# Decoder layer: earlier issue of the residual and context loads at the mixer's end, with a separate semaphore for the residual

A Trainium2 kernel in raw Bass, reviewed for correctness before it was run.

## The reference

~~~python
import numpy as np
import jax
import jax.numpy as jnp
def _softmax(x, axis=-1):
    return jax.nn.softmax(x, axis=axis)
def _gelu(x):
    return jax.nn.gelu(x, approximate=True)
def _silu(x):
    return jax.nn.silu(x)
def _sigmoid(x):
    return jax.nn.sigmoid(x)
def _layernorm(x, axis=-1, eps=1e-05):
    m = jnp.mean(x, axis=axis, keepdims=True)
    v = jnp.var(x, axis=axis, keepdims=True)
    return (x - m) / jnp.sqrt(v + eps)
def _scatter_add(tgt, idx, src, axis=0):
    return tgt.at[idx].add(src)
def _segment_sum(src, seg, n):
    return jax.ops.segment_sum(src, seg, n)
kernel_name = 'mk_decoder_postln_d1_seqx_r8_3e6045'
def setup_inputs(seed: int=0):
    np.random.seed(seed)
    _w = jnp.asarray
    def _rec_inputs():
        import jax
        import jax.numpy as jnp
        _rk = jax.random.key(seed)
        x = -0.000125 + 0.9999 * jax.random.normal(jax.random.fold_in(_rk, 1), (4, 256, 256), jnp.float32)
        _lenS = 256 - jax.random.randint(jax.random.fold_in(_rk, 7), (4,), 0, max(1, 256 // 4) + 1, jnp.int32)
        _lenS2 = 256 - jax.random.randint(jax.random.fold_in(_rk, 8), (4,), 0, max(1, 256 // 4) + 1, jnp.int32)
        itok_BxS_13_99985 = jax.random.randint(jax.random.fold_in(_rk, 11), (4, 256), 13, 99986, jnp.int32)
        _ctx_2048P = jax.random.normal(jax.random.fold_in(_rk, 12), (4, 16, 256), jnp.float32)
        _ctx_2048c = jax.random.dirichlet(jax.random.fold_in(_rk, 512), 0.3 * jnp.ones((16,), jnp.float32), (4, 256))
        _ctx_2048t = jnp.einsum('bsk,bkd->bsd', _ctx_2048c, _ctx_2048P)
        _ctx_2048t = _ctx_2048t * jax.lax.rsqrt(jnp.mean(jnp.square(_ctx_2048t)) + 1e-12) * 0.953939
        ctx_2048 = 6.82029e-06 + 0.0200006 * (_ctx_2048t + 0.3 * jax.random.normal(jax.random.fold_in(_rk, 612), (4, 256, 256), jnp.float32))
        return (x, itok_BxS_13_99985, ctx_2048)
    x, itok_BxS_13_99985, ctx_2048 = _rec_inputs()
    def _L0_attn_setup():
        import jax, jax.numpy as jnp
        import numpy as np
        DIM, H, P, N = (256, 32, 64, 128)
        K = 4
        def _causal_conv(u, w):
            T = u.shape[1]
            up = jnp.pad(u, ((0, 0), (K - 1, 0), (0, 0), (0, 0)))
            out = jnp.zeros_like(u)
            for k in range(K):
                out = out + up[:, k:k + T] * w[:, :, k]
            return out
        key = jax.random.key(seed)
        ks = jax.random.split(key, 8)
        proj_dim = 2 * H * P + 2 * H * N + H
        x = jax.random.normal(ks[0], (2, 256, DIM), dtype=jnp.float32)
        Win = jax.random.normal(ks[1], (proj_dim, DIM), dtype=jnp.float32) * 0.02
        Wout = jax.random.normal(ks[2], (DIM, H * P), dtype=jnp.float32) * 0.02
        A_log = jnp.linspace(-3.0, -1.0, H, dtype=jnp.float32)
        dt_bias = jnp.zeros((H,), dtype=jnp.float32)
        conv_w_x = jax.random.normal(ks[3], (H, P, K), dtype=jnp.float32) * 0.1
        conv_w_b = jax.random.normal(ks[4], (H, N, K), dtype=jnp.float32) * 0.1
        conv_w_c = jax.random.normal(ks[5], (H, N, K), dtype=jnp.float32) * 0.1
        return {'x': x, 'Win': Win, 'Wout': Wout, 'A_log': A_log, 'dt_bias': dt_bias, 'conv_w_x': conv_w_x, 'conv_w_b': conv_w_b, 'conv_w_c': conv_w_c}
    _L0_attn_all = _L0_attn_setup()
    _L0_attn_in = {k: v for k, v in _L0_attn_all.items() if k in ('Win', 'Wout', 'A_log', 'dt_bias', 'conv_w_x', 'conv_w_b', 'conv_w_c')}
    del _L0_attn_all
    def _L0_xattn_setup():
        import jax, jax.numpy as jnp
        import numpy as np
        B, S, D = (4, 512, 256)
        E = 4
        F = 1024 // E
        VOCAB = 12500
        key = jax.random.key(seed)
        k1, k2, k3, k4, k5 = jax.random.split(key, 5)
        hidden_states = jax.random.normal(k1, (B, S, D), dtype=jnp.float32)
        token_ids = jax.random.randint(k2, (B, S), 0, VOCAB, dtype=jnp.int64)
        Wg = jax.random.normal(k3, (E, F, D), dtype=jnp.float32) * 0.02
        Wu = jax.random.normal(k4, (E, F, D), dtype=jnp.float32) * 0.02
        Wd = jax.random.normal(k5, (E, D, F), dtype=jnp.float32) * 0.02
        return {'hidden_states': hidden_states, 'token_ids': token_ids, 'Wg': Wg, 'Wu': Wu, 'Wd': Wd}
    _L0_xattn_all = _L0_xattn_setup()
    _L0_xattn_in = {k: v for k, v in _L0_xattn_all.items() if k in ()}
    del _L0_xattn_all
    def _L0_ffn_setup():
        import jax, jax.numpy as jnp
        import numpy as np
        E = 16
        K = 2
        D = 256
        F = 176
        B, S = (4, 256)
        def _swiglu(x, wg, wu, wd):
            return jax.nn.silu(x @ wg.T) * (x @ wu.T) @ wd.T
        key = jax.random.key(seed)
        ks = jax.random.split(key, 8)
        sc = 0.02
        return {'x': jax.random.normal(ks[0], (B, S, D), jnp.float32), 'gate_w': jax.random.normal(ks[1], (E, D), jnp.float32) * sc, 'w_gate': jax.random.normal(ks[2], (E, F, D), jnp.float32) * sc, 'w_up': jax.random.normal(ks[3], (E, F, D), jnp.float32) * sc, 'w_down': jax.random.normal(ks[4], (E, D, F), jnp.float32) * sc, 'sw_gate': jax.random.normal(ks[5], (F, D), jnp.float32) * sc, 'sw_up': jax.random.normal(ks[6], (F, D), jnp.float32) * sc, 'sw_down': jax.random.normal(ks[7], (D, F), jnp.float32) * sc, 'expert_bias': jnp.zeros((E,), jnp.float32)}
    _L0_ffn_all = _L0_ffn_setup()
    _L0_ffn_in = {k: v for k, v in _L0_ffn_all.items() if k in ('gate_w', 'w_gate', 'w_up', 'w_down', 'sw_gate', 'sw_up', 'sw_down', 'expert_bias')}
    del _L0_ffn_all
    return {'x': x, 'itok_BxS_13_99985': itok_BxS_13_99985, 'ctx_2048': ctx_2048, 'L0_attn_Win': _L0_attn_in['Win'], 'L0_attn_Wout': _L0_attn_in['Wout'], 'L0_attn_A_log': _L0_attn_in['A_log'], 'L0_attn_dt_bias': _L0_attn_in['dt_bias'], 'L0_attn_conv_w_x': _L0_attn_in['conv_w_x'], 'L0_attn_conv_w_b': _L0_attn_in['conv_w_b'], 'L0_attn_conv_w_c': _L0_attn_in['conv_w_c'], 'L0_ffn_gate_w': _L0_ffn_in['gate_w'], 'L0_ffn_w_gate': _L0_ffn_in['w_gate'], 'L0_ffn_w_up': _L0_ffn_in['w_up'], 'L0_ffn_w_down': _L0_ffn_in['w_down'], 'L0_ffn_sw_gate': _L0_ffn_in['sw_gate'], 'L0_ffn_sw_up': _L0_ffn_in['sw_up'], 'L0_ffn_sw_down': _L0_ffn_in['sw_down'], 'L0_ffn_expert_bias': _L0_ffn_in['expert_bias']}
def reference(x, itok_BxS_13_99985, ctx_2048, L0_attn_Win, L0_attn_Wout, L0_attn_A_log, L0_attn_dt_bias, L0_attn_conv_w_x, L0_attn_conv_w_b, L0_attn_conv_w_c, L0_ffn_gate_w, L0_ffn_w_gate, L0_ffn_w_up, L0_ffn_w_down, L0_ffn_sw_gate, L0_ffn_sw_up, L0_ffn_sw_down, L0_ffn_expert_bias):
    import jax
    import jax.numpy as jnp
    def _L0_attn_ref(x, Win, Wout, A_log, dt_bias, conv_w_x, conv_w_b, conv_w_c):
        import jax, jax.numpy as jnp
        import numpy as np
        DIM, H, P, N = (256, 32, 64, 128)
        K = 4
        def _causal_conv(u, w):
            T = u.shape[1]
            up = jnp.pad(u, ((0, 0), (K - 1, 0), (0, 0), (0, 0)))
            out = jnp.zeros_like(u)
            for k in range(K):
                out = out + up[:, k:k + T] * w[:, :, k]
            return out
        B, T, _ = x.shape
        proj = x @ Win.T
        x_ssm = proj[..., :H * P].reshape(B, T, H, P)
        z = proj[..., H * P:2 * H * P].reshape(B, T, H, P)
        Bm = proj[..., 2 * H * P:2 * H * P + H * N].reshape(B, T, H, N)
        Cm = proj[..., 2 * H * P + H * N:2 * H * P + 2 * H * N].reshape(B, T, H, N)
        dt_raw = proj[..., 2 * H * P + 2 * H * N:]
        dt = jax.nn.softplus(dt_raw + dt_bias)
        xc = jax.nn.silu(_causal_conv(x_ssm, conv_w_x))
        Bc = jax.nn.silu(_causal_conv(Bm, conv_w_b))
        Cc = jax.nn.silu(_causal_conv(Cm, conv_w_c))
        A = -jnp.exp(A_log)
        decay = jnp.exp(dt * A)
        dtx = dt[..., None] * xc
        def step(h, inp):
            dec_t, dtx_t, B_t, C_t = inp
            h = dec_t[..., None, None] * h + dtx_t[..., None] * B_t[:, :, None, :]
            y = jnp.einsum('bhpn,bhn->bhp', h, C_t)
            return (h, y)
        h0 = jnp.zeros((B, H, P, N), dtype=x.dtype)
        xs = (jnp.moveaxis(decay, 1, 0), jnp.moveaxis(dtx, 1, 0), jnp.moveaxis(Bc, 1, 0), jnp.moveaxis(Cc, 1, 0))
        _, ys = jax.lax.scan(step, h0, xs)
        y = jnp.moveaxis(ys, 0, 1)
        y = y * jax.lax.rsqrt(jnp.mean(y * y, axis=-1, keepdims=True) + 1e-06)
        y = y * jax.nn.silu(z)
        return y.reshape(B, T, H * P) @ Wout.T
    def _L0_xattn_ref(hidden_states, token_ids, Wg, Wu, Wd):
        import jax, jax.numpy as jnp
        import numpy as np
        B, S, D = (4, 512, 256)
        E = 4
        F = 1024 // E
        VOCAB = 12500
        tokens_per_expert = VOCAB // E
        tid = jnp.clip(token_ids, 0, VOCAB - 1)
        expert_ids = jnp.minimum(tid // tokens_per_expert, E - 1)
        out = jnp.zeros_like(hidden_states)
        for e in range(E):
            g = jax.nn.silu(jnp.einsum('bsd,fd->bsf', hidden_states, Wg[e]))
            u = jnp.einsum('bsd,fd->bsf', hidden_states, Wu[e])
            y = jnp.einsum('bsf,df->bsd', g * u, Wd[e])
            out = jnp.where((expert_ids == e)[..., None], y, out)
        return out
    def _L0_ffn_ref(x, gate_w, w_gate, w_up, w_down, sw_gate, sw_up, sw_down, expert_bias):
        import jax, jax.numpy as jnp
        import numpy as np
        E = 16
        K = 2
        D = 256
        F = 176
        B, S = (4, 256)
        def _swiglu(x, wg, wu, wd):
            return jax.nn.silu(x @ wg.T) * (x @ wu.T) @ wd.T
        b, s, d = x.shape
        flat = x.reshape(-1, d)
        logits = flat @ gate_w.T
        probs = jax.nn.softmax(logits, axis=-1)
        biased = logits + expert_bias
        _, top_idx = jax.lax.top_k(biased, K)
        top_w = jnp.take_along_axis(probs, top_idx, axis=-1)
        top_w = top_w / jnp.sum(top_w, axis=-1, keepdims=True)
        combine = jnp.sum(jax.nn.one_hot(top_idx, E, dtype=flat.dtype) * top_w[..., None], axis=1)
        out = jnp.zeros_like(flat)
        for e in range(E):
            out = out + combine[:, e:e + 1] * _swiglu(flat, w_gate[e], w_up[e], w_down[e])
        out = out + _swiglu(flat, sw_gate, sw_up, sw_down)
        return out.reshape(b, s, d)
    x = _layernorm(x + _L0_attn_ref(x, L0_attn_Win, L0_attn_Wout, L0_attn_A_log, L0_attn_dt_bias, L0_attn_conv_w_x, L0_attn_conv_w_b, L0_attn_conv_w_c), axis=-1)
    x = _layernorm(x + _L0_xattn_ref(x, itok_BxS_13_99985, ctx_2048, ctx_2048, ctx_2048), axis=-1)
    x = _layernorm(x + _L0_ffn_ref(x, L0_ffn_gate_w, L0_ffn_w_gate, L0_ffn_w_up, L0_ffn_w_down, L0_ffn_sw_gate, L0_ffn_sw_up, L0_ffn_sw_down, L0_ffn_expert_bias), axis=-1)
    return x
_drawn_inputs = setup_inputs
def setup_inputs(seed=0):
    import zlib
    import numpy as np
    out = dict(_drawn_inputs(seed))
    spreads = {'L0_attn_dt_bias': (0.0, 0.8), 'L0_ffn_expert_bias': (0.0, 0.8)}
    factors = {'L0_ffn_gate_w': 6.203,
     'L0_ffn_w_gate': 5.742,
     'L0_ffn_w_up': 5.654,
     'L0_ffn_w_down': 5.648,
     'L0_ffn_sw_gate': 4.119,
     'L0_ffn_sw_up': 4.064,
     'L0_ffn_sw_down': 4.09}
    for name, (base, spread) in spreads.items():
        noise = np.random.default_rng([zlib.crc32(name.encode()), seed]).standard_normal(out[name].shape)
        drawn = base * np.exp(spread * noise) if base else spread * noise
        out[name] = jnp.asarray(drawn.astype(out[name].dtype))
    for name, factor in factors.items():
        out[name] = (out[name] * factor).astype(out[name].dtype)
    return out
~~~

## The kernel before

This version passed the check below.

Parts that the change does not touch are left out, as marked.

~~~python
import concourse.bass as bass
from concourse import mybir
from contextlib import ExitStack
F32 = mybir.dt.float32
F32R = mybir.dt.float32r
BF16 = mybir.dt.bfloat16
I32 = mybir.dt.int32
ALU = mybir.AluOpType
ACT = mybir.ActivationFunctionType
AX = mybir.AxisListType
P = 128
NB, T, D = 4, 256, 256
NT = NB * T
TB = NT // P
KD = D // P
H, HP, N, TAPS = 32, 64, 128, 4
NPAIR = H // 2
NTILE = 6
NCONV = NTILE - 1
PW = NTILE * P
RAWW = KD * PW + NCONV * TAPS
TAPS_OF = [[(slice(h, h + 1), s) for h in (0, 1) for s in (1, 2, 3)] if m == 0 else
           [(slice(0, 2), 1), (slice(0, 2), 2), (slice(0, 1), 3), (slice(1, 2), 3)] for m in range(NCONV)]
TAP_AT = [sum(len(t) for t in TAPS_OF[:m]) for m in range(NCONV + 1)]
TAP_N = TAP_AT[NCONV]
UNITS = 2 * NB
SC = T + P
EX = 4
VOCAB = 12500
TPE = VOCAB // EX
NE, FF = 16, 176
FT = FF - P
UP = 64
GU = ((0, P), (P, 2 * P), (2 * P, 2 * P + UP + FT))
GW = GU[2][1]
ME = NE + 1
RW = KD * GW + 2 * D
NEG = -1.0e30
PAD = -3.0e38
HIT = 3.0e38
LN_EPS = 1e-5
RMS_EPS = 1e-6
def build_layer(nc, xT, x, winT, wdtT, a_log, dt_bias, woutT, ids, ctxT, gateT, ebias, wexp, out):
    comb_dram = nc.dram_tensor("comb_scratch", (NE, NT), F32, kind="Internal").ap()
    cum_dram = nc.dram_tensor("cum_scratch", (H, NT), F32, kind="Internal").ap()
    with ExitStack() as ctx:
        def sb(name, shape, dt=F32):
            return ctx.enter_context(nc.sbuf_tensor(name, shape, dt))
        def sem(name):
            return ctx.enter_context(nc.semaphore(name))
        ps = ctx.enter_context(nc.psum_tensor("ps", [P, 8, 512], F32))
# ... lines 52 to 76 left out
        with ExitStack() as mixer:
            w_hi, w_lo, decay = (mixer.enter_context(nc.sbuf_tensor(name, shape, dt)) for name, shape, dt in
# ... lines 79 to 86 left out
        conv_f = conv[:, :, :, :].rearrange("p a b t -> p (a b t)")
        at = [0]
        def carve(n):
            at[0] += n
            return conv_f[:, at[0] - n:at[0]]
        x_tok = carve(TB * D).rearrange("p (b d) -> p b d", b=TB)
        x1 = carve(TB * D).rearrange("p (b d) -> p b d", b=TB)
        x2 = x_tok
        x1T = carve(KD * NT).rearrange("p (k t) -> p k t", k=KD)
        ctx_w = carve(EX * KD * D).rearrange("p (e k f) -> p e k f", e=EX, k=KD)
        xm = w_raw[:, :, 0:KD * 512].rearrange("p r (k t) -> p r k t", k=KD)
        emask = carve(EX * NT // 2).bitcast(BF16).rearrange("p (e t) -> p e t", e=EX)
        gm = [t.rearrange("p e (k t) -> p e k t", k=KD) for t in
              (y_all[:, 0:4, :], cum_b[:, :, :, :].rearrange("p a b t -> p (a b) t"))]
        g_sb = y_all[:, 4, :].rearrange("p (k t) -> p k t", k=KD)
        sg_sb = y_all[:, 5, :].rearrange("p (k t) -> p k t", k=KD)
        x2T = y_all[:, 6:8, :]
        exp_raw = y_all[:, 8:12, :].rearrange("p a t -> p (a t)")[:, 0:2 * RW].rearrange("p (r w) -> p r w", r=2)
        gate_w = y_all[:, 12, 0:KD * NE].rearrange("p (k e) -> p k e", k=KD)
        eb_sb = y_all[:, 12, 64:64 + NE]
        r0 = y_all[:, 13, :]
        NBI = NE + 6
        biased = r0[:, 0:TB * NBI].rearrange("p (b e) -> p b e", b=TB)
        taken = r0[:, 256:256 + TB * NBI].rearrange("p (b e) -> p b e", b=TB)
        top8 = r0[:, 512:512 + TB * 8].rearrange("p (b e) -> p b e", b=TB)
        logit = r0[:, 640:640 + TB * NE].rearrange("p (b e) -> p b e", b=TB)
        ew = r0[:, 768:768 + TB * NE].rearrange("p (b e) -> p b e", b=TB)
        lmax = r0[:, 900:900 + TB]
        lsum = r0[:, 908:908 + TB]
        lrec = r0[:, 916:916 + TB]
        comb = y_all[:, 14, 0:NE * TB].rearrange("p (e b) -> p e b", e=NE)
        comb_t = y_all[:, 14, 256:256 + NE * TB]
        h_a = y_all[:, 0, :].rearrange("p (r t) -> p r t", r=2)
        h_b = y_all[:, 1, :].rearrange("p (r t) -> p r t", r=2)
        comb_b = y_all[:, 2:4, :]
        ln_r = xs[:, 0:4, :].rearrange("p (r a) d -> p r (a d)", r=2)
        ids_sb = z_gate[:, 0, :].bitcast(I32)
        ge_b = z_gate[:, 1, :].bitcast(BF16)[:, 0:NT]
        w_hi_f, w_lo_f = (t[:, :, :].rearrange("p a w -> p (a w)") for t in (w_hi, w_lo))
        e_hi, e_lo = (t[:, 0:2 * RW].rearrange("p (r w) -> p r w", r=2) for t in (w_hi_f, w_lo_f))
        a_hi = [h_r[:, 0, :], w_hi_f[:, 2 * RW:2 * RW + 512]]
        a_lo = [h_r[:, 1, :], w_lo_f[:, 2 * RW:2 * RW + 512]]
        names = ("ld_x ld_c z_const st_cum d_x d_dt a_dt s_dt s_dtT d_dtT "
                 "w_split u_done p_arg s_done xt_done y_done ms_done "
                 "a_copy a_z a_silu a_decay a_sq a_ln a_rs "
                 "v_tap v_xs v_m v_yz v_y "
                 "ld_wo ld_late ln_st "
                 "p_mask v_xm h_done a_sg v_g v_gm "
                 "o0 o1 o2 r0 r1 r2 s0 s1 s2 l0 l1 l2 q0 q1 q2 n0 n1 n2 t0 t1 a_t0 a_t1 v_t1 "
                 "lg_done v_rt a_el v_comb p_ex p_tail gu_done a_s v_t v_w a_hi v_lo s_ct v_ct st_comb dn_done st_out")
        S = {n: sem(n) for n in names.split()}
        ld_w = [sem("ld_w0"), sem("ld_w1")]
        ld_cum = [sem("ld_cum0"), sem("ld_cum1")]
        ld_ex = [sem("ld_ex0"), sem("ld_ex1")]
        ld_cb = [sem("ld_cb0"), sem("ld_cb1")]
        block = ctx.enter_context(nc.Block())
        def ge(e, s, value):
            if not (isinstance(value, int) and value <= 0):
                e.wait_ge(s, value)
        def steps(e, step, after_first=None):
            step(0, 0, True, False, False)
            if after_first:
                after_first()
            step(1, 1, True, True, False)
            with e.Fori(0, (NPAIR - 2) // 2) as k:
                step(k * 2 + 2, 0, True, True, True)
                step(k * 2 + 3, 1, True, True, True)
            step(NPAIR, 0, False, True, True)
            step(NPAIR + 1, 1, False, False, True)
        def half_read(n, f):
            if f >= 2 * NCONV:
                return S["a_z"], n * 2 + (f - 2 * NCONV) + 1
            m, h = f // 2, f % 2
            return S["v_tap"], n * TAP_N + TAP_AT[m] + 1 + [
                i for i, (on, s) in enumerate(TAPS_OF[m]) if s == TAPS - 1 and on.start == h][0]
        def t1_bank(b):
            return 6 if b == TB - 2 else 2 + b % 2
        def hidden_read(j, t):
            return (S["a_s"], j * 2 + 1) if t == 0 else (S["v_t"], j * 2 + t)
        def experts(e, step):
            step(0, 0, True)
            step(1, 1, False)
            with e.Fori(0, (ME - 3) // 2) as k:
                step(k * 2 + 2, 0, False)
                step(k * 2 + 3, 1, False)
            step(ME - 1, 0, False)
        cols = [(b * T, b * T + P) for b in range(NB)]
        def o1_bank(b):
            return (0, 1, 4, 5)[b % 4]
        @block.sync
        def _(sp):
            sp.dma_start(xT_raw, xT.rearrange("(k p) t -> p k t", p=P)).then_inc(S["ld_x"], 16)
            sp.dma_start(wdt, wdtT.rearrange("(k p) h -> p k h", p=P)).then_inc(S["ld_c"], 16)
            sp.dma_start(head_c[:, 0:1], dt_bias.rearrange("(h o) -> h o", o=1)).then_inc(S["ld_c"], 16)
            sp.dma_start(head_c[:, 1:2], a_log.rearrange("(h o) -> h o", o=1)).then_inc(S["ld_c"], 16)
            def load_pair(n, par):
                sp.dma_start(w_raw[:, par, :], winT[bass.ds(n, 1)].rearrange("a p w -> p (a w)")
                             ).then_inc(ld_w[par], 16)
            def load_cum(n, par):
                row = cum_dram[bass.ds(2 * n, 2), :].rearrange("(o h) t -> o h t", o=1)
                sp.dma_start(cum_b[:, par, :, :], row.broadcast_to([P, 2, NT])).then_inc(ld_cum[par], 16)
            load_pair(0, 0)
            load_pair(1, 1)
            sp.wait_ge(S["d_dt"], 3)
            sp.dma_start(cum_dram, dt_cum).then_inc(S["st_cum"], 16)
            sp.wait_ge(S["st_cum"], 16)
            load_cum(0, 0)
            load_cum(1, 1)
            with sp.Fori(0, (NPAIR - 2) // 2) as k:
                for par in range(2):
                    n = k * 2 + par
                    ge(sp, S["v_tap"], n * TAP_N + TAP_N)
                    load_pair(n + 2, par)
                    ge(sp, S["p_arg"], n * 3 * NB + 3 * NB)
                    load_cum(n + 2, par)
            sp.wait_ge(S["u_done"], NPAIR * 2 * NTILE)
            sp.dma_start(wo_sb[:, :, :], woutT.rearrange("(i p) d -> p i d", p=P)).then_inc(S["ld_wo"], 16)
            sp.wait_ge(S["v_m"], NPAIR * UNITS)
            sp.wait_ge(S["s_done"], NPAIR * UNITS)
            sp.wait_ge(S["v_xs"], 2 * NPAIR)
            sp.wait_ge(S["xt_done"], 2 * NPAIR)
            sp.wait_ge(S["v_y"], 2 * NPAIR)
            sp.dma_start(x_tok, x.rearrange("(b p) d -> p b d", p=P)).then_inc(S["ld_late"], 16)
            sp.dma_start(ids_sb, ids.rearrange("(o t) -> o t", o=1).broadcast_to([P, NT])
                         ).then_inc(S["ld_late"], 16)
            sp.dma_start(ctx_w, ctxT.rearrange("e (k p) f -> p e k f", p=P)).then_inc(S["ld_late"], 16)
            sp.wait_ge(S["o0"], TB)
            sp.dma_start(gate_w, gateT.rearrange("(k p) e -> p k e", p=P)).then_inc(S["ld_late"], 16)
            sp.dma_start(eb_sb, ebias.rearrange("(o e) -> o e", o=1).broadcast_to([P, NE])
                         ).then_inc(S["ld_late"], 16)
            def load_expert(n, par):
                sp.dma_start(exp_raw[:, par, :], wexp[bass.ds(n, 1)].rearrange("a p w -> p (a w)")
                             ).then_inc(ld_ex[par], 16)
            load_expert(0, 0)
            load_expert(1, 1)
            def next_expert(n, par):
                ge(sp, S["p_ex"], n * 2 + 2)
                load_expert(n + 2, par)
            def load_comb(n, par):
                sp.dma_start(comb_b[:, par, :], comb_dram[bass.ds(n - 1, 1), :].broadcast_to([P, NT])
                             ).then_inc(ld_cb[par], 16)
            next_expert(0, 0)
            sp.wait_ge(S["v_ct"], 1)
            sp.dma_start(comb_dram.rearrange("e (b t) -> (e b) t", b=TB), comb_t).then_inc(S["st_comb"], 16)
            sp.wait_ge(S["st_comb"], 16)
            load_comb(1, 1)
            load_comb(2, 0)
            with sp.Fori(0, (ME - 3) // 2) as k:
                for par in (1, 0):
                    n = k * 2 + 2 - par
                    next_expert(n, par)
                    ge(sp, S["v_w"], n * 4)
                    load_comb(n + 2, par)
            for b in range(TB):
                sp.wait_ge(S["n2"], b + 1)
                sp.dma_start(out[b * P:(b + 1) * P, :], x1[:, b, :]).then_inc(S["st_out"], 16)
            sp.wait_ge(S["st_out"], 16 * TB)
        @block.gpsimd
        def _(pool):
            made = [0]
            def link(ins):
                made[0] += 1
                ins.then_inc(S["z_const"], 1)
                pool.wait_ge(S["z_const"], made[0])
            link(pool.memset(zero[:, :], 0.0))
            link(pool.memset(ident[:, :], 0.0))
            link(pool.memset(one[:, :], 1.0))
            link(pool.affine_select(out=ident[:, :], in_=ident[:, :], compare_op=ALU.not_equal, fill=1.0,
                                    base=0, pattern=[[-1, P]], channel_multiplier=1))
            link(pool.memset(mean_w[:, :], 0.0))
            link(pool.memset(mean_w[0:HP, 0:HP], 1.0 / HP))
            link(pool.memset(mean_w[HP:P, HP:P], 1.0 / HP))
# ... lines 259 to 271 left out
                                   ).then_inc(S["w_split"], 1)
            def log_decay(q, qp, b):
                if b == 0:
                    pool.wait_ge(ld_cum[qp], q * 8 + (16 if qp == 0 else 8))
                if not (isinstance(q, int) and q < 1 and b < 2):
                    ge(pool, S["v_m"], q * UNITS + 2 * b - 2)
                for j, (c, t) in enumerate(((0, T), (T, SC))):
                    pool.tensor_tensor(decay[:, 2 * (b % 2):2 * (b % 2) + 2, c:t],
                                       cum_b[:, qp, :, b * T + j * P:(b + 1) * T],
                                       cum_tok[:, 2 * b + j, bass.ds(q * 2, 2)].unsqueeze(2)
                                       .broadcast_to([P, 2, t - c]), ALU.subtract).then_inc(S["p_arg"], 1)
                ge(pool, S["p_arg"], q * 12 + 3 * b + 2)
                diag = decay[:, 2 * (b % 2):2 * (b % 2) + 2, :].rearrange("p h (j t) -> p h j t", t=P)[:, :, 0:3:2, :]
                pool.tensor_tensor(diag, diag, mask[:, :].unsqueeze(1).unsqueeze(1).broadcast_to([P, 2, 2, P]),
                                   ALU.add).then_inc(S["p_arg"], 1)
            def norm(p, pp, g):
                ge(pool, S["a_rs"], p * 2 + g + 1)
                ge(pool, S["v_yz"], p * 2 + g + 1)
                h = slice(g * 512, (g + 1) * 512)
                dst = y_all[:, bass.ds(p, 1), h].rearrange("p a t -> p (a t)")
                pool.tensor_tensor(dst, z_gate[:, pp, h], y_rs[:, g, :], ALU.mult).then_inc(S["v_y"], 1)
            def step(n, par, split_next, mid, tail):
                if mid:
                    log_decay(n - 1, 1 - par, 0)
                    log_decay(n - 1, 1 - par, 1)
                if split_next:
                    split(n + 1, 1 - par)
                if tail:
                    norm(n - 2, par, 0)
                if mid:
                    log_decay(n - 1, 1 - par, 2)
                    log_decay(n - 1, 1 - par, 3)
                if tail:
                    norm(n - 2, par, 1)
            pool.wait_ge(S["w_split"], 2)
            split(1, 1)
            pool.wait_ge(S["st_cum"], 16)
            pool.wait_ge(S["d_dtT"], 1)
            step(1, 1, True, True, False)
            with pool.Fori(0, (NPAIR - 4) // 2) as k:
                step(k * 2 + 2, 0, True, True, True)
                step(k * 2 + 3, 1, True, True, True)
            step(NPAIR - 2, 0, True, True, True)
            step(NPAIR - 1, 1, False, True, True)
            step(NPAIR, 0, False, True, True)
            step(NPAIR + 1, 1, False, False, True)
            pool.wait_ge(S["ld_late"], 48)
            mk = [0]
            def mlink(ins):
                mk[0] += 1
                ins.then_inc(S["p_mask"], 1)
                pool.wait_ge(S["p_mask"], mk[0])
            mlink(pool.tensor_scalar(emask[:, 0, :], ids_sb, float(TPE), None, ALU.is_lt))
            mlink(pool.tensor_scalar(emask[:, 1, :], ids_sb, float(TPE), None, ALU.is_ge))
            mlink(pool.tensor_scalar(ge_b, ids_sb, float(2 * TPE), None, ALU.is_ge))
            mlink(pool.tensor_scalar(emask[:, 3, :], ids_sb, float(3 * TPE), None, ALU.is_ge))
            mlink(pool.tensor_tensor(emask[:, 1, :], emask[:, 1, :], ge_b, ALU.subtract))
            mlink(pool.tensor_tensor(emask[:, 2, :], ge_b, emask[:, 3, :], ALU.subtract))
            def split_expert(n, par, first=False):
                pool.wait_ge(ld_ex[par], n * 8 + (16 if par == 0 else 8))
                if not (isinstance(n, int) and n < 2):
                    ge(pool, S["dn_done"], (n - 1) * TB)
                raw = exp_raw[:, par, :]
                pool.tensor_tensor(e_hi[:, par, :], raw, zero[:, :].broadcast_to([P, RW]), ALU.add).then_inc(S["p_ex"], 1)
                ge(pool, S["p_ex"], n * 2 + 1)
                pool.tensor_tensor(e_lo[:, par, :], raw, e_hi[:, par, :].bitcast(F32), ALU.subtract
                                   ).then_inc(S["p_ex"], 1)
            pool.wait_ge(S["u_done"], 12 * NPAIR)
            gap = h_tail[32:UP, :, :].rearrange("p r t -> p (r t)")
            z = zero[32:UP, :].broadcast_to([UP - 32, 1024])
            pool.tensor_tensor(gap, z, z, ALU.add).then_inc(S["p_tail"], 1)
            pool.wait_ge(S["p_tail"], 1)
            experts(pool, split_expert)
        @block.tensor
        def _(pe):
            pe.wait_ge(S["ld_x"], 16)
            pe.wait_ge(S["ld_c"], 48)
            for hf in range(2):
                for k in range(KD):
                    mm = pe.matmul(ps[0:H, 4 + hf, :], wdt[:, k, :], xT_raw[:, k, hf * 512:(hf + 1) * 512],
                                   start=(k == 0), stop=(k == KD - 1))
            mm.then_inc(S["s_dt"], 1)
            def turn_dt():
                pe.wait_ge(S["d_dt"], 3)
                pe.wait_ge(S["z_const"], 9)
                for i, src in enumerate((dt_l, dt_cum)):
                    for b in range(TB):
                        mm = pe.transpose(ps[:, 4 + i, b * H:(b + 1) * H], src[:, b * P:(b + 1) * P],
                                          ident[0:H, 0:H])
                mm.then_inc(S["s_dtT"], 1)
                pe.wait_ge(S["d_dtT"], 1)
            def out_project(b, first, end):
                if first == 0:
                    pe.wait_ge(S["ld_wo"], 16)
                    pe.wait_ge(S["v_y"], 2 * NPAIR - 2)
                if end == NPAIR:
# ... lines 368 to 417 left out
                    pe.matmul(y, xs[:, 2 * b, ch], scores[:, u % 2, 0:T], start=True, stop=False,
                              skip_group_check=True)
                    pe.matmul(y[:, P:T], xs[:, 2 * b + 1, ch], scores[:, u % 2, T:SC], start=False, stop=True,
                              skip_group_check=True).then_inc(S["y_done"], 1)
                def mean_square(p, g):
                    ge(pe, S["a_sq"], p * 2 + g + 1)
                    ge(pe, S["v_yz"], p * 2 + g + 1)
                    pe.matmul(ps[:, 6 + g, :], mean_w[:, :], y_sq[:, :], start=True, stop=True
                              ).then_inc(S["ms_done"], 1)
                if front:
                    ge(pe, S["w_split"], n * 2 + 2)
                    if isinstance(n, int) and n == 0:
                        pe.wait_ge(S["d_x"], 2)
                for j in range(2 * NTILE):
                    if front:
                        project(j)
                    if tail and j == 0:
                        mix(r, 7)
                        mean_square(r, 0)
                        if isinstance(n, int) and n == NPAIR + 1:
                            pe.wait_ge(S["a_z"], 2 * NPAIR)
                            out_project(0, 0, NPAIR - 1)
                    if mid and j < 2:
                        x_to_tokens(j)
                    if mid and 3 <= j < 3 + UNITS:
                        score(j - 3)
                    if mid and 4 <= j < 3 + UNITS:
                        mix(q, j - 4)
                    if tail and j == 3:
                        mean_square(r, 1)
            steps(pe, step, turn_dt)
            def turn(b, n_sem, a_sem, t_sem, src, bank):
                pe.wait_ge(n_sem, b + 1)
                if b >= 2:
                    pe.wait_ge(a_sem, b - 1)
                for k in range(KD):
                    mm = pe.transpose(ps[:, bank, k * P:(k + 1) * P], src[:, b, k * P:(k + 1) * P],
                                      ident[:, :])
                mm.then_inc(t_sem, 1)
            out_project(1, 0, NPAIR - 1)
            for b in range(TB):
                if b >= 2:
                    ge(pe, S["r0"], b - 1)
                out_project(b, NPAIR - 1 if b < 2 else 0, NPAIR)
                if b >= 2:
                    turn(b - 2, S["n0"], S["a_t0"], S["t0"], x1, 2 + b % 2)
            pe.wait_ge(S["ld_late"], 48)
            for hf in range(2):
                for e in range(EX):
                    pe.wait_ge(S["v_xm"], hf * EX + e + 1)
                    for m in range(2):
                        for k in range(KD):
                            mm = pe.matmul(ps[:, 4 + 2 * hf + m, :], ctx_w[:, e, k, m * P:(m + 1) * P],
                                           xm[:, e % 2, k, :], start=(e == 0 and k == 0),
                                           stop=(e == EX - 1 and k == KD - 1))
                    mm.then_inc(S["h_done"], 1)
                if hf == 0:
                    for b in (TB - 2, TB - 1):
                        turn(b, S["n0"], S["a_t0"], S["t0"], x1, 2 + b % 2)
            def router(b):
                pe.wait_ge(S["a_t1"], b + 1)
                for k in range(KD):
                    mm = pe.matmul(ps[:, 7, b * NE:(b + 1) * NE], x2T[:, k, b * P:(b + 1) * P], gate_w[:, k, :],
                                   start=(k == 0), stop=(k == KD - 1))
                mm.then_inc(S["lg_done"], 1)
            pe.wait_ge(S["ld_late"], 80)
            for b in range(TB):
                pe.wait_ge(S["v_gm"], (b // 4) * EX + EX)
                if b >= 4:
                    pe.wait_ge(S["r1"], b - 3)
                else:
                    pe.wait_ge(S["v_g"], 1)
                for e in range(EX):
                    for k in range(KD):
                        mm = pe.matmul(ps[:, o1_bank(b), 0:D], gm[b // 4][:, e, k, (b % 4) * P:(b % 4) * P + P],
                                       ctx_w[:, e, k, :], start=(e == 0 and k == 0),
                                       stop=(e == EX - 1 and k == KD - 1))
                mm.then_inc(S["o1"], 1)
                if b >= 2:
                    turn(b - 2, S["n1"], S["a_t1"], S["t1"], x2, t1_bank(b - 2))
                if b == 3:
                    pe.wait_ge(S["v_g"], 2)
                if b >= 3:
                    router(b - 3)
            def hidden(n, par, hf, c):
                if isinstance(n, int) and n < 2:
                    j = 2 * n + hf
                    if 3 * j + c >= 4:
                        i, t = divmod(3 * j + c - 4, 3)
                        pe.wait_ge(*hidden_read(i, t))
                else:
                    i, t = divmod(3 * hf + c - 4 + 12, 3)
                    ge(pe, *hidden_read(n * 2 + (i - 4), t))
                bank = (3 * (2 * par + hf) + c) % 4
                lo, hi = GU[c]
                i = 0
                for k in range(KD):
                    w = slice(k * GW + lo, k * GW + hi)
                    for wp, xp in ((e_hi, x_hi), (e_hi, x_lo), (e_lo, x_hi)):
                        mm = pe.matmul(ps[0:hi - lo, bank, :], wp[:, par, w], xp[:, k, hf * 512:(hf + 1) * 512],
                                       start=(i == 0), stop=(i == 5))
                        i += 1
                mm.then_inc(S["gu_done"], 1)
            def down(n, par, first, hf):
                ge(pe, S["v_lo"], n * 4 + 2 * hf + 2)
                if first and hf == 1:
                    pe.wait_ge(S["v_ct"], 1)
                for b in range(4 * hf, 4 * hf + 4):
                    t = slice((b % 4) * P, (b % 4) * P + P)
                    main = slice(KD * GW, KD * GW + D)
                    tail = slice(KD * GW + D, KD * GW + 2 * D)
                    ops = [(a_hi[hf][:, t], e_hi[:, par, main]), (a_hi[hf][:, t], e_lo[:, par, main]),
# ... lines 530 to 716 left out
        def _(dve):
# ... lines 718 to 794 left out
                            tap(m, i)
            steps(dve, step, take_dt)
            def ln_front(b, i, src, res):
                r = ln_r[:, b % 2, :]
                if i < 2:
                    dve.wait_ge(S[f"o{i}"], b + 1)
                else:
                    dve.wait_ge(S["dn_done"], (ME - 1) * TB + (b // 2) * 2 + 2)
                if b >= 2:
                    dve.wait_ge(S[f"n{i}"], b - 1)
                dve.tensor_tensor(r, src, res, ALU.add).then_inc(S[f"r{i}"], 1)
                dve.wait_ge(S[f"r{i}"], b + 1)
                stat(dve.bn_stats(ln_s[:, b % 2, :], r))
                dve.bn_aggr(ln_m[:, b % 2, :], ln_s[:, b % 2, :]).then_inc(S[f"s{i}"], 1)
            def ln_back(b, i, dst):
                dve.wait_ge(S[f"q{i}"], b + 1)
                dve.wait_ge(S[f"s{i}"], b + 1)
                dve.tensor_scalar(dst, ln_r[:, b % 2, :], ln_m[:, b % 2, 0:1], ln_v[:, b % 2, 1:2],
                                  ALU.subtract, ALU.mult).then_inc(S[f"n{i}"], 1)
            stats = [0]
            def stat(ins):
                stats[0] += 1
                ins.then_inc(S["ln_st"], 1)
                dve.wait_ge(S["ln_st"], stats[0])
            def mask_x(i):
                hf, e = i // EX, i % EX
                if i == 0:
                    dve.wait_ge(S["p_mask"], 6)
                dve.wait_ge(S["a_t0"], 4 * hf + 4)
                if i >= 2:
                    dve.wait_ge(S["h_done"], i - 1)
                t = slice(hf * 512, (hf + 1) * 512)
                dve.tensor_tensor(xm[:, e % 2, :, :], x1T[:, :, t],
                                  emask[:, e, t].unsqueeze(1).broadcast_to([P, KD, 512]), ALU.mult
                                  ).then_inc(S["v_xm"], 1)
            def gate_g(hf):
                dve.wait_ge(S["a_sg"], hf + 1)
                if hf:
                    dve.wait_ge(S["v_gm"], EX)
                dve.tensor_tensor(g_sb, sg_sb, ps[:, 4 + 2 * hf:6 + 2 * hf, :], ALU.mult).then_inc(S["v_g"], 1)
                dve.wait_ge(S["v_g"], hf + 1)
            def mask_g(hf, e):
                t = slice(hf * 512, (hf + 1) * 512)
                dve.tensor_tensor(gm[hf][:, e, :, :], g_sb,
                                  emask[:, e, t].unsqueeze(1).broadcast_to([P, KD, 512]), ALU.mult
                                  ).then_inc(S["v_gm"], 1)
            dve.wait_ge(S["ld_late"], 48)
            for b in range(TB):
                if b == TB - 1:
                    mask_x(0)
                    mask_x(1)
                ln_front(b, 0, ps[:, b % 2, 0:D], x_tok[:, b, :])
                if b >= 1:
                    ln_back(b - 1, 0, x1[:, b - 1, :])
            ln_back(TB - 1, 0, x1[:, TB - 1, :])
            for i in range(2, 6):
                mask_x(i)
            gate_g(0)
            mask_x(6)
            mask_g(0, 0)
            mask_x(7)
            for e in range(1, EX):
                mask_g(0, e)
            gate_g(1)
            for e in range(EX):
                mask_g(1, e)
            def split_x2(hf):
                t = slice(hf * 512, (hf + 1) * 512)
                dve.wait_ge(S["a_t1"], 4 * hf + 4)
                dve.tensor_copy(x_hi[:, :, t], x2T[:, :, t]).then_inc(S["v_t1"], 1)
                dve.wait_ge(S["v_t1"], 2 * hf + 1)
                dve.tensor_tensor(x_lo[:, :, t], x2T[:, :, t], x_hi[:, :, t].bitcast(F32), ALU.subtract
                                  ).then_inc(S["v_t1"], 1)
            for b in range(TB):
                ln_front(b, 1, ps[:, o1_bank(b), 0:D], x1[:, b, :])
                if b >= 1:
                    ln_back(b - 1, 1, x2[:, b - 1, :])
                if b == TB - 2:
                    split_x2(0)
            ln_back(TB - 1, 1, x2[:, TB - 1, :])
            split_x2(1)
            made = [0]
            def rlink(ins):
                made[0] += 1
                ins.then_inc(S["v_rt"], 1)
                dve.wait_ge(S["v_rt"], made[0])
            dve.wait_ge(S["lg_done"], TB)
            dve.wait_ge(S["ld_late"], 80)
            lg = ps[:, 7, 0:TB * NE].rearrange("p (b e) -> p b e", b=TB)
            dve.tensor_copy(logit, lg).then_inc(S["v_rt"], 1)
            dve.tensor_tensor(biased[:, :, 0:NE], lg, eb_sb.unsqueeze(1).broadcast_to([P, TB, NE]), ALU.add
                              ).then_inc(S["v_rt"], 1)
            made[0] = 2
            dve.wait_ge(S["v_rt"], 2)
            rlink(dve.tensor_reduce(lmax, logit, AX.X, ALU.max))
            rlink(dve.tensor_tensor(ew, logit, lmax.unsqueeze(2).broadcast_to([P, TB, NE]), ALU.subtract))
            rlink(dve.memset(biased[:, :, NE:NBI], PAD))
            for b in range(TB):
                ins = dve.max(top8[:, b, :], biased[:, b, 0:NE])
            rlink(ins)
            rlink(dve.memset(top8[:, :, 2:8], PAD))
            for b in range(TB):
                ins = dve.match_replace(out=taken[:, b, :], in_to_replace=top8[:, b, :],
                                        in_values=biased[:, b, :], imm_value=HIT)
            rlink(ins)
            rlink(dve.tensor_tensor(taken[:, :, 0:NE], taken[:, :, 0:NE], biased[:, :, 0:NE], ALU.not_equal))
            dve.wait_ge(S["a_el"], 1)
            rlink(dve.tensor_tensor(ew, ew, taken[:, :, 0:NE], ALU.mult))
            rlink(dve.tensor_reduce(lsum, ew, AX.X, ALU.add))
            rlink(dve.reciprocal(lrec, lsum))
            dve.tensor_tensor(comb.rearrange("p e b -> p b e"), ew,
                              lrec.unsqueeze(2).broadcast_to([P, TB, NE]), ALU.mult).then_inc(S["v_comb"], 1)
            def expert(n, par, first):
                for hf in range(2):
                    for tail in (0, 1):
                        bank = (3 * (2 * par + hf) + 1 + tail) % 4
                        h = h_b[UP:UP + FT, hf, :] if tail else h_a[:, hf, :]
                        up = ps[UP:UP + FT, bank, :] if tail else ps[:, bank, :]
                        ge(dve, S["gu_done"], n * 6 + 3 * hf + 2 + tail)
                        ge(dve, S["a_s"], n * 4 + 2 * hf + 1 + tail)
                        dve.tensor_tensor(h, h, up, ALU.mult).then_inc(S["v_t"], 1)
                        if not first:
                            ge(dve, S["v_t"], n * 4 + 2 * hf + 1 + tail)
                            if hf == 0 and tail == 0:
                                ge(dve, ld_cb[par], n * 8 + (8 if par else 0))
                            w = comb_b[UP:UP + FT, par, :] if tail else comb_b[:, par, :]
                            dve.tensor_tensor(h, h, w[:, hf * 512:(hf + 1) * 512], ALU.mult
                                              ).then_inc(S["v_w"], 1)
                        ge(dve, S["a_hi"], n * 4 + 2 * hf + 1 + tail)
                        if tail and first and hf == 0:
                            dve.wait_ge(S["p_tail"], 1)
                        hi, lo = ((h_tail[UP:UP + FT, hf, :], h_tail[0:FT, hf, :]) if tail else
                                  (a_hi[hf], a_lo[hf]))
                        dve.tensor_tensor(lo, h, hi.bitcast(F32), ALU.subtract).then_inc(S["v_lo"], 1)
# ... lines 929 to 937 left out
_OUT = (NB, T, D)
def kernel(**inputs):
# ... lines 940 to 970 left out
    arrays = {
        "xT": x.T, "x": x, "winT": np.stack(pairs), "wdtT": win[o_dt:].T,
        "a_log": g["L0_attn_A_log"], "dt_bias": g["L0_attn_dt_bias"], "woutT": g["L0_attn_Wout"].T,
        "ids": g["itok_BxS_13_99985"].reshape(NT), "ctxT": g["ctx_2048"].transpose(0, 2, 1),
        "gateT": g["L0_ffn_gate_w"].T, "ebias": g["L0_ffn_expert_bias"],
        "wexp": np.concatenate([gu, dn], 2),
# ... lines 977 to 979 left out
    args = [nc.dram_tensor(n, a.shape, mybir.dt.from_np(a.dtype), kind="ExternalInput").ap()
            for n, a in arrays.items()]
    out = nc.dram_tensor("out", (NT, D), F32, kind="ExternalOutput").ap()
# ... lines 983 to 986 left out
~~~

## The change

The loads of `x_tok` and `ctx_w` go into space carved from `conv`, which is free once the last scores and token transposes are done, so they need not wait for the last gated norm. The change issues both before `sp.wait_ge(S["v_y"], 2 * NPAIR)` and keeps only the `ids_sb` load, which reuses `z_gate`, behind it. The residual gets its own semaphore `ld_xt`, so the Vector engine can start the first layer norm without waiting for the ids and the context weights. The `ld_late` thresholds drop by 16 to match.

~~~diff
--- before.py
+++ after.py
@@ -129,9 +129,9 @@
         names = ("ld_x ld_c z_const st_cum d_x d_dt a_dt s_dt s_dtT d_dtT "
                  "w_split u_done p_arg s_done xt_done y_done ms_done "
                  "a_copy a_z a_silu a_decay a_sq a_ln a_rs "
                  "v_tap v_xs v_m v_yz v_y "
-                 "ld_wo ld_late ln_st "
+                 "ld_wo ld_xt ld_late ln_st "
                  "p_mask v_xm h_done a_sg v_g v_gm "
                  "o0 o1 o2 r0 r1 r2 s0 s1 s2 l0 l1 l2 q0 q1 q2 n0 n1 n2 t0 t1 a_t0 a_t1 v_t1 "
                  "lg_done v_rt a_el v_comb p_ex p_tail gu_done a_s v_t v_w a_hi v_lo s_ct v_ct st_comb dn_done st_out")
         S = {n: sem(n) for n in names.split()}
@@ -204,13 +204,13 @@
             sp.wait_ge(S["v_m"], NPAIR * UNITS)
             sp.wait_ge(S["s_done"], NPAIR * UNITS)
             sp.wait_ge(S["v_xs"], 2 * NPAIR)
             sp.wait_ge(S["xt_done"], 2 * NPAIR)
+            sp.dma_start(x_tok, x.rearrange("(b p) d -> p b d", p=P)).then_inc(S["ld_xt"], 16)
+            sp.dma_start(ctx_w, ctxT.rearrange("e (k p) f -> p e k f", p=P)).then_inc(S["ld_late"], 16)
             sp.wait_ge(S["v_y"], 2 * NPAIR)
-            sp.dma_start(x_tok, x.rearrange("(b p) d -> p b d", p=P)).then_inc(S["ld_late"], 16)
             sp.dma_start(ids_sb, ids.rearrange("(o t) -> o t", o=1).broadcast_to([P, NT])
                          ).then_inc(S["ld_late"], 16)
-            sp.dma_start(ctx_w, ctxT.rearrange("e (k p) f -> p e k f", p=P)).then_inc(S["ld_late"], 16)
             sp.wait_ge(S["o0"], TB)
             sp.dma_start(gate_w, gateT.rearrange("(k p) e -> p k e", p=P)).then_inc(S["ld_late"], 16)
             sp.dma_start(eb_sb, ebias.rearrange("(o e) -> o e", o=1).broadcast_to([P, NE])
                          ).then_inc(S["ld_late"], 16)
@@ -314,9 +314,9 @@
             step(NPAIR - 2, 0, True, True, True)
             step(NPAIR - 1, 1, False, True, True)
             step(NPAIR, 0, False, True, True)
             step(NPAIR + 1, 1, False, False, True)
-            pool.wait_ge(S["ld_late"], 48)
+            pool.wait_ge(S["ld_late"], 32)
             mk = [0]
             def mlink(ins):
                 mk[0] += 1
                 ins.then_inc(S["p_mask"], 1)
@@ -460,9 +460,9 @@
                     ge(pe, S["r0"], b - 1)
                 out_project(b, NPAIR - 1 if b < 2 else 0, NPAIR)
                 if b >= 2:
                     turn(b - 2, S["n0"], S["a_t0"], S["t0"], x1, 2 + b % 2)
-            pe.wait_ge(S["ld_late"], 48)
+            pe.wait_ge(S["ld_late"], 32)
             for hf in range(2):
                 for e in range(EX):
                     pe.wait_ge(S["v_xm"], hf * EX + e + 1)
                     for m in range(2):
@@ -479,9 +479,9 @@
                 for k in range(KD):
                     mm = pe.matmul(ps[:, 7, b * NE:(b + 1) * NE], x2T[:, k, b * P:(b + 1) * P], gate_w[:, k, :],
                                    start=(k == 0), stop=(k == KD - 1))
                 mm.then_inc(S["lg_done"], 1)
-            pe.wait_ge(S["ld_late"], 80)
+            pe.wait_ge(S["ld_late"], 64)
             for b in range(TB):
                 pe.wait_ge(S["v_gm"], (b // 4) * EX + EX)
                 if b >= 4:
                     pe.wait_ge(S["r1"], b - 3)
@@ -837,9 +837,9 @@
                 t = slice(hf * 512, (hf + 1) * 512)
                 dve.tensor_tensor(gm[hf][:, e, :, :], g_sb,
                                   emask[:, e, t].unsqueeze(1).broadcast_to([P, KD, 512]), ALU.mult
                                   ).then_inc(S["v_gm"], 1)
-            dve.wait_ge(S["ld_late"], 48)
+            dve.wait_ge(S["ld_xt"], 16)
             for b in range(TB):
                 if b == TB - 1:
                     mask_x(0)
                     mask_x(1)
@@ -878,9 +878,9 @@
                 made[0] += 1
                 ins.then_inc(S["v_rt"], 1)
                 dve.wait_ge(S["v_rt"], made[0])
             dve.wait_ge(S["lg_done"], TB)
-            dve.wait_ge(S["ld_late"], 80)
+            dve.wait_ge(S["ld_late"], 64)
             lg = ps[:, 7, 0:TB * NE].rearrange("p (b e) -> p b e", b=TB)
             dve.tensor_copy(logit, lg).then_inc(S["v_rt"], 1)
             dve.tensor_tensor(biased[:, :, 0:NE], lg, eb_sb.unsqueeze(1).broadcast_to([P, TB, NE]), ALU.add
                               ).then_inc(S["v_rt"], 1)
~~~

## The check

The check is the build for the chip, then a run in the instruction-level simulator with its race detector on. The run must end, and the outputs must be finite and agree with the reference within bounds. The ways it can end:

A. it passes
B. a data race: two accesses to the same memory (SBUF, PSUM or DRAM) that nothing orders, a PSUM bank conflict among them
C. a semaphore race: a wait that different increments can meet, or an increment or clear that is not ordered with a wait and can change what the wait sees
D. deadlock or hang: instructions wait on each other for ever, whether the build finds the cycle, the simulator stops, or the run times out
E. NaN or inf turns up in an output or on the way
F. wrong values: finite, but they differ from the reference by more than the check allows
G. a read of memory that was never written or still holds another tile's data, or an access out of bounds
H. the build refuses the kernel: no space, an operand or instruction that the hardware rules do not allow, or a check of the builder such as low-precision accumulation
I. the chip stops the program with an error

## The review, before the run

**Early writes into `conv`.** `x_tok` is `conv_f` columns 0..2047 and `ctx_w` is columns 6144..8191. In the code shown, the last readers of `conv` are the token transposes and the scores on PE. SP still waits for `xt_done` at 2*NPAIR = 32 and `s_done` at NPAIR*UNITS = 128 before either DMA. The conv writers precede those PE reads. `v_y` protects `z_gate`, and the `ids_sb` load stays behind it. Safe, as far as the omitted lines allow.

**Vector engine starting on `ld_xt`.** It read only `x_tok` under the old wait, and the new wait of 16 matches one DMA. `ln_r` overlays `xs`, but `ln_front` also waits for `o0`, a PE increment issued after the last `mix`. `x1` is written after `o0` too. `mask_x(0)` waits for `p_mask` 6 before touching `xm` over `w_raw`. Safe.

**Totals.** `ld_late` now receives ctx, ids, gate and eb, which is 64. The two waits for 64 need all four, so they are unambiguous. No wait asks for more than arrives, and SP gains no new wait, so no deadlock appears.

**Waits for 32 on `ld_late`.** Pool and PE both use `wait_ge(S["ld_late"], 32)` to mean that ctx and ids have landed. That holds only if the gate and eb DMAs cannot increment `ld_late` before those two finish. SP issues gate and eb after `sp.wait_ge(S["o0"], TB)`, so the question is what `o0` = 8 implies.

- Before the change, DVE waited for `ld_late` 48 ahead of its first `ln_front`. `out_project(b)` for b >= 2 waits for `r0` at b-1, so `o0` = 8 implied `r0` >= 6. That implied x, ids and ctx had all landed, and the gate DMA was ordered behind the full 48.
- After the change, `r0` up to 6 depends on `ld_xt`, `o0` and `n0`, and not on `ld_late`.
- `out_project(7)` needs `r0` >= 6, which is `ln_front(5)`. The earlier `turn(4)` needs `n0` >= 5, which is `ln_back(4)`.
- DVE's first indirect dependence on `ld_late` is `mask_x(0)` through `p_mask`. It sits at b == TB-1 = 7, after all of those.
- PE's own wait for 32 comes after the whole `out_project` loop. SP never waits on `ld_late`.

So `o0` can reach 8 and SP can issue gate and eb with ctx or ids still outstanding. The value 32 can then be ids 16 + gate 16, or gate 16 + eb 16, or any mixture of partial counts.

The Trainium skill's page "DMA: Bandwidth & Descriptors" says completions are not FIFO per issuing engine. It also says that two in-flight DMAs on one semaphore can fill each other's count. The shared SP queue therefore does not repair the order.

If the wait were met that way, Pool would build `emask` from unloaded ids, or PE would multiply by an unloaded `ctx_w`. In a simulated run ctx and ids probably land well before eight projections finish, so values and finiteness should hold. The fault would be reported as a semaphore wait that different increments can satisfy.

The double-buffered loads keep one semaphore per in-flight slot (`ld_w`, `ld_cum`, `ld_ex`, `ld_cb`). That suggests the check is strict about this pattern.

The old code also left Pool's wait unordered with the gate increment. It was harmless there, because the first 48 were already complete before gate could start. The new code loses that property.

**Other points.** Shapes, dtypes, PSUM banks and arithmetic are unchanged, and `ld_xt` is added to `names`. One extra semaphore is unlikely to exhaust the supply.

**Least trusted place:** the two `ld_late` waits for 32, against the gate and eb increments released by `o0`. The remaining doubt is whether the detector judges possible increments or only the ones seen in the run.

Chances: A 0.22, B 0.06, C 0.66, D 0.01, E 0.01, F 0.01, G 0.01, H 0.01, I 0.01.

Forecast: C

## The result

The version failed with a semaphore race.

~~~text
SemaphoreRace: SP (I-137) increments semaphore 131:ld_late from 32 to 48 and is not ordered after Pool (I-639)'s wait for it >= 32, which can be met by SP (I-133) (incremented it to 16), SP (I-135) (incremented it to 32) and also by SP (I-135) (incremented it to 32) and this update: on hardware the wait may pass after either.
~~~

## The repair

A later version passed the same check. Against the failing version:

~~~diff
--- before.py
+++ after.py
@@ -124,19 +124,19 @@
         ge_b = z_gate[:, 1, :].bitcast(BF16)[:, 0:NT]
         w_hi_f, w_lo_f = (t[:, :, :].rearrange("p a w -> p (a w)") for t in (w_hi, w_lo))
         e_hi, e_lo = (t[:, 0:2 * RW].rearrange("p (r w) -> p r w", r=2) for t in (w_hi_f, w_lo_f))
         a_hi = [h_r[:, 0, :], w_hi_f[:, 2 * RW:2 * RW + 512]]
         a_lo = [h_r[:, 1, :], w_lo_f[:, 2 * RW:2 * RW + 512]]
         names = ("ld_x ld_c z_const st_cum d_x d_dt a_dt s_dt s_dtT d_dtT "
                  "w_split u_done p_arg s_done xt_done y_done ms_done "
                  "a_copy a_z a_silu a_decay a_sq a_ln a_rs "
                  "v_tap v_xs v_m v_yz v_y "
-                 "ld_wo ld_xt ld_late ln_st "
+                 "ld_wo ld_xt ld_late ld_rt ln_st "
                  "p_mask v_xm h_done a_sg v_g v_gm "
                  "o0 o1 o2 r0 r1 r2 s0 s1 s2 l0 l1 l2 q0 q1 q2 n0 n1 n2 t0 t1 a_t0 a_t1 v_t1 "
                  "lg_done v_rt a_el v_comb p_ex p_tail gu_done a_s v_t v_w a_hi v_lo s_ct v_ct st_comb dn_done st_out")
         S = {n: sem(n) for n in names.split()}
         ld_w = [sem("ld_w0"), sem("ld_w1")]
         ld_cum = [sem("ld_cum0"), sem("ld_cum1")]
         ld_ex = [sem("ld_ex0"), sem("ld_ex1")]
         ld_cb = [sem("ld_cb0"), sem("ld_cb1")]
         block = ctx.enter_context(nc.Block())
@@ -205,21 +205,21 @@
             sp.wait_ge(S["s_done"], NPAIR * UNITS)
             sp.wait_ge(S["v_xs"], 2 * NPAIR)
             sp.wait_ge(S["xt_done"], 2 * NPAIR)
             sp.dma_start(x_tok, x.rearrange("(b p) d -> p b d", p=P)).then_inc(S["ld_xt"], 16)
             sp.dma_start(ctx_w, ctxT.rearrange("e (k p) f -> p e k f", p=P)).then_inc(S["ld_late"], 16)
             sp.wait_ge(S["v_y"], 2 * NPAIR)
             sp.dma_start(ids_sb, ids.rearrange("(o t) -> o t", o=1).broadcast_to([P, NT])
                          ).then_inc(S["ld_late"], 16)
             sp.wait_ge(S["o0"], TB)
-            sp.dma_start(gate_w, gateT.rearrange("(k p) e -> p k e", p=P)).then_inc(S["ld_late"], 16)
+            sp.dma_start(gate_w, gateT.rearrange("(k p) e -> p k e", p=P)).then_inc(S["ld_rt"], 16)
             sp.dma_start(eb_sb, ebias.rearrange("(o e) -> o e", o=1).broadcast_to([P, NE])
-                         ).then_inc(S["ld_late"], 16)
+                         ).then_inc(S["ld_rt"], 16)
             def load_expert(n, par):
                 sp.dma_start(exp_raw[:, par, :], wexp[bass.ds(n, 1)].rearrange("a p w -> p (a w)")
                              ).then_inc(ld_ex[par], 16)
             load_expert(0, 0)
             load_expert(1, 1)
             def next_expert(n, par):
                 ge(sp, S["p_ex"], n * 2 + 2)
                 load_expert(n + 2, par)
             def load_comb(n, par):
@@ -474,19 +474,19 @@
                 if hf == 0:
                     for b in (TB - 2, TB - 1):
                         turn(b, S["n0"], S["a_t0"], S["t0"], x1, 2 + b % 2)
             def router(b):
                 pe.wait_ge(S["a_t1"], b + 1)
                 for k in range(KD):
                     mm = pe.matmul(ps[:, 7, b * NE:(b + 1) * NE], x2T[:, k, b * P:(b + 1) * P], gate_w[:, k, :],
                                    start=(k == 0), stop=(k == KD - 1))
                 mm.then_inc(S["lg_done"], 1)
-            pe.wait_ge(S["ld_late"], 64)
+            pe.wait_ge(S["ld_rt"], 32)
             for b in range(TB):
                 pe.wait_ge(S["v_gm"], (b // 4) * EX + EX)
                 if b >= 4:
                     pe.wait_ge(S["r1"], b - 3)
                 else:
                     pe.wait_ge(S["v_g"], 1)
                 for e in range(EX):
                     for k in range(KD):
                         mm = pe.matmul(ps[:, o1_bank(b), 0:D], gm[b // 4][:, e, k, (b % 4) * P:(b % 4) * P + P],
@@ -873,19 +873,19 @@
                     split_x2(0)
             ln_back(TB - 1, 1, x2[:, TB - 1, :])
             split_x2(1)
             made = [0]
             def rlink(ins):
                 made[0] += 1
                 ins.then_inc(S["v_rt"], 1)
                 dve.wait_ge(S["v_rt"], made[0])
             dve.wait_ge(S["lg_done"], TB)
-            dve.wait_ge(S["ld_late"], 64)
+            dve.wait_ge(S["ld_rt"], 32)
             lg = ps[:, 7, 0:TB * NE].rearrange("p (b e) -> p b e", b=TB)
             dve.tensor_copy(logit, lg).then_inc(S["v_rt"], 1)
             dve.tensor_tensor(biased[:, :, 0:NE], lg, eb_sb.unsqueeze(1).broadcast_to([P, TB, NE]), ALU.add
                               ).then_inc(S["v_rt"], 1)
             made[0] = 2
             dve.wait_ge(S["v_rt"], 2)
             rlink(dve.tensor_reduce(lmax, logit, AX.X, ALU.max))
             rlink(dve.tensor_tensor(ew, logit, lmax.unsqueeze(2).broadcast_to([P, TB, NE]), ALU.subtract))
             rlink(dve.memset(biased[:, :, NE:NBI], PAD))
~~~

## Which parts matter

Each of these was run through the same check:

- only the part of the repair at lines 133 to 133 (from `"ld_wo ld_xt ld_late ln_st "`) of the failing version: failed with a semaphore race, as before
- the repair without its part at lines 214 to 216 (from `sp.dma_start(gate_w, gateT.rearrange("(k p) e -> p k e", p=P)).then_in`) of the failing version: failed with a semaphore race, as before
- the repair without its part at lines 483 to 483 (from `pe.wait_ge(S["ld_late"], 64)`) of the failing version: deadlocked ("DeadlockException: Deadlock detected! / simulate(): machine quiescent with 24 timeline(s) still parked — deadlock: /   core 0 I-144: parked on SemWait { wait: SyncWait { sync_type: semaphore, id: 176, ant_name: Some("v_ct"), wait_mode: sem_ge_imm, wait_value: Some(1), wait_reg: None }, receive_overhead_ns: 0 }")
- the repair without its part at lines 882 to 882 (from `dve.wait_ge(S["ld_late"], 64)`) of the failing version: deadlocked ("DeadlockException: Deadlock detected! / simulate(): machine quiescent with 55 timeline(s) still parked — deadlock: /   core 0 I-144: parked on SemWait { wait: SyncWait { sync_type: semaphore, id: 176, ant_name: Some("v_ct"), wait_mode: sem_ge_imm, wait_value: Some(1), wait_reg: None }, receive_overhead_ns: 0 }")

## Why

**The fault.** After the change, `ld_late` receives four loads of 16 each: `ctx_w`, `ids_sb`, `gate_w`, `eb_sb`. Pool and PE use `wait_ge(S["ld_late"], 32)` to mean that the first two have landed. That holds only if the gate and bias loads cannot add to the count before both earlier loads are complete.

The only thing between `ids_sb` and the gate load on SP is `sp.wait_ge(S["o0"], TB)`. In the version before, this wait was enough:

- DVE waited for `ld_late` 48 before its first `ln_front`.
- PE's `out_project(7)` waits for `r0` at 6, which comes from `ln_front(5)`.
- So `o0` = 8 implied that x, ids and ctx had all landed, and no gate increment could help to meet a wait for 48.

The change turned DVE's wait into `dve.wait_ge(S["ld_xt"], 16)`. Now, of the late loads, `r0` up to 6 and `n0` up to 5 need `x_tok` alone. DVE's first dependence on ids is `mask_x(0)`, through `p_mask`, and it stands at `b == TB - 1`, behind `ln_front(6)`. PE's own wait for 32 stands behind the whole `out_project` loop. In the code shown, nothing that `o0` = 8 requires needs ids or ctx.

**The message.** By SP's code order, I-133, I-135 and I-137 are the ctx, ids and gate loads; this reading is an inference. In the run they counted 16, 32, 48 in the intended order. The detector still objects, because I-137 is not ordered after Pool's wait, and I-135 plus I-137 also make 32. In that case ctx would be the load still missing. Pool's masks do not read `ctx_w`, but PE has the same wait for 32 and does read it. For Pool the harmful sums are those in which ids is not complete, such as ctx plus gate.

**The repair.** The cure moves the gate and bias increments to `ld_rt`. Then `ld_late` ends at 32 and a wait for 32 needs both ctx and ids. `ld_rt` also ends at 32, and its waits need both gate and bias. No sum is ambiguous, so this is a real cure and not a silencing.

The runs of parts agree:

- The line that adds the name, alone, leaves the race. It only declares the semaphore.
- The repair without the move of the two increments (lines 214 to 216) still races.
- Without PE's new wait, the run deadlocks. PE's `pe.wait_ge(S["ld_late"], 64)` stands before the `o1` loop and the router matmuls, and `ld_late` never passes 32. PE therefore never produces `lg_done` for DVE.
- Without DVE's new wait, the run also deadlocks. `dve.wait_ge(S["ld_late"], 64)` stands before the logits are copied and before `v_comb`.

In both deadlocks the printed waiter I-144 is parked on `v_ct`. PE waits for `v_ct` too, but by its number I-144 is SP's wait, which comes after the gate and bias loads have been issued. It is most likely downstream of the stuck PE or DVE and not the origin; the lines that produce `v_ct` are left out.

So the two new waits did not remove the race; they follow from the move. No part of the repair is idle.

**Not settled.** The message names only Pool's wait, so whether PE's wait would have been reported next is not shown. An SP wait for `ld_late` 32 before the gate load should also order the increments, with the thresholds of 64 kept (not run).

## On a chip

It could do harm: a wait for 32 that passes on gate increments would let Pool build `emask` from ids not yet landed, or let PE multiply by a `ctx_w` not yet landed, giving wrong values with no error. This rests on the Trainium skill's "DMA: Bandwidth & Descriptors", by which completions are not FIFO per issuing engine and loads sharing a semaphore can fill each other's count. Most of the output projection work stands between the ids load and the gate load, so it would probably be rare; no chip run is shown.

## The review in hindsight

The review was right. The deciding step was asking "what `o0` = 8 implies" before and after the change. It walked `r0`, `n0` and `p_mask` and found that "DVE's first indirect dependence on `ld_late` is `mask_x(0)`", too late to hold back the gate load. It also explained why the old version passed although Pool's wait was unordered with the gate increment there too.

Its remaining doubt was "whether the detector judges possible increments or only the ones seen in the run". The message settles it: the count went 16, 32, 48 in the intended order and was still reported.

One small flaw: it did not match each sum to the reader it hurts. Ids plus gate, the first sum it lists and the one in the message, would leave Pool's masks correct and harm only PE's use of `ctx_w`. Ctx plus gate, which would harm Pool, is not listed by name.

## What to carry to other kernels

When a wait is moved to a new semaphore or lowered, look for other orderings that the old wait carried. Here DVE's wait for 48 was also what kept the later loads from counting early. For each wait below the final total of a shared DMA semaphore, show that every later increment is issued only after the awaited loads have landed; issue order on one queue does not show it. Otherwise give the later loads their own semaphore and move all of their waits with them, since a wait left on the old one at its old total then never completes.
